# A change to a kernel

A Trainium2 kernel in Tile for eight cores. Each change is traced through the code before it is run; then its result is given, and at the end why.

## The inputs

From the reference program:

~~~python
kernel_name = 'mk_conv_seq_d1_conv_nchw512_1da565'
_drawn_inputs = setup_float32
def setup_float32(seed: int = 0):
    np.random.seed(seed)
    _w = jnp.asarray
    def _rec_inputs():
        import jax
        import jax.numpy as jnp
        _gk = jax.random.key(0)
        x = 7.22e-05 + 1 * jax.random.normal(jax.random.fold_in(_gk, 1), (16, 512, 32, 32), jnp.float32)
        return x
    x = _rec_inputs()
    def _L0_conv_setup():
        import jax, jax.numpy as jnp
        import numpy as np
        NUM_HEADS = 8
        NUM_GROUPS = 32
        EPS = 1e-05
        def group_norm(x, w, b):
            B, C, H, W = x.shape
            xg = x.reshape(B, NUM_GROUPS, -1)
            mean = xg.mean(axis=-1, keepdims=True)
            var = xg.var(axis=-1, keepdims=True)
            xg = (xg - mean) * jax.lax.rsqrt(var + EPS)
            return xg.reshape(B, C, H, W) * w[None, :, None, None] + b[None, :, None, None]
        key = jax.random.key(0)
        ks = jax.random.split(key, 3)
        B, C, H, W = (16, 512, 32, 32)
        x = jax.random.normal(ks[0], (B, C, H, W), dtype=jnp.float32)
        norm_w = jnp.ones((C,), jnp.float32)
        norm_b = jnp.zeros((C,), jnp.float32)
        qkv_w = jax.random.normal(ks[1], (3 * C, C), dtype=jnp.float32) * C ** (-0.5)
        qkv_b = jnp.zeros((3 * C,), jnp.float32)
        proj_w = jax.random.normal(ks[2], (C, C), dtype=jnp.float32) * C ** (-0.5)
        proj_b = jnp.zeros((C,), jnp.float32)
        return {'x': x, 'norm_w': norm_w, 'norm_b': norm_b, 'qkv_w': qkv_w, 'qkv_b': qkv_b, 'proj_w': proj_w, 'proj_b': proj_b}
    _L0_conv_all = _L0_conv_setup()
    _L0_conv_in = {k: v for k, v in _L0_conv_all.items() if k in ('norm_w', 'norm_b', 'qkv_w', 'qkv_b', 'proj_w', 'proj_b', )}
    del _L0_conv_all
    return {
        "x": x,
        "L0_conv_norm_w": _L0_conv_in["norm_w"],
        "L0_conv_norm_b": _L0_conv_in["norm_b"],
        "L0_conv_qkv_w": _L0_conv_in["qkv_w"],
        "L0_conv_qkv_b": _L0_conv_in["qkv_b"],
        "L0_conv_proj_w": _L0_conv_in["proj_w"],
        "L0_conv_proj_b": _L0_conv_in["proj_b"],
    }
def setup_float32(seed=0):
    import zlib
    import numpy as np
    out = dict(_drawn_inputs(seed))
    spreads = {'L0_conv_norm_w': (1.0, 0.2),
     'L0_conv_norm_b': (0.0, 0.1),
     'L0_conv_qkv_b': (0.0, 0.1),
     'L0_conv_proj_b': (0.0, 0.1)}
    factors = {}
    for name, (base, spread) in spreads.items():
        noise = np.random.default_rng([zlib.crc32(name.encode()), seed]).standard_normal(out[name].shape)
        drawn = base * np.exp(spread * noise) if base else spread * noise
        out[name] = jnp.asarray(drawn.astype(out[name].dtype))
    for name, factor in factors.items():
        out[name] = (out[name] * factor).astype(out[name].dtype)
    return out
def setup_inputs():
    return {k: jnp.asarray(v).astype(jnp.bfloat16) for k, v in setup_float32(0).items()}
~~~

## The kernel

This version passes the check below.

~~~python
import contextlib
import numpy as np
from concourse import bass, mybir
from concourse.libnrt import (
    PhysicalAddress,
    get_dma_mask_from_physical,
    logical_to_physical_core_id,
)
BF = mybir.dt.bfloat16
F32 = mybir.dt.float32
I32 = mybir.dt.int32
ALU = mybir.AluOpType
ACTF = mybir.ActivationFunctionType
ENG = mybir.EngineType
X = mybir.AxisListType.X
XY = mybir.AxisListType.XY
NB = 2
C = 512
L = 1024
NH = 8
SCALE = 0.125
EPS = 1e-5
QC = 256
SHIFT = 40.0
R_LO, R_HI = 1e-30, 1e30
def input_shard_spec():
    return {"x": (("core_a", "core_b", "hbm"), None, None, None)}
@contextlib.contextmanager
def _tile(t):
    yield t
def _route(arm):
    lg = arm.logical % 128
    rank = lg % 8
    dst = logical_to_physical_core_id(lg - rank, arm.node_id_4, trn_type="TRN2")
    return rank, PhysicalAddress.from_phys(dst), get_dma_mask_from_physical(arm.pa.phys, dst)
def kernel(tc, ins, outs):
    nc = tc.nc
    out = outs[0]
    chunks = [
        (0, 0, 512, 0, 4), (0, 512, 512, 0, 2), (0, 512, 512, 2, 4), (1, 0, 512, 0, 2),
        (1, 0, 512, 2, 4), (1, 512, 256, 0, 2), (1, 512, 256, 2, 4), (1, 768, 256, 0, 1),
        (1, 768, 256, 2, 3), (1, 768, 256, 1, 2), (1, 768, 256, 3, 4),
    ]
    nch = len(chunks)
    recv = [
        nc.dram_tensor(f"recv{j}", [8, o1 - o0, 128, n], BF)
        for j, (_, _, n, o0, o1) in enumerate(chunks * 2)
    ]
    near = range(nch - 7, nch)
    ident_np = np.eye(128, dtype=mybir.dt.np(BF))
    grp_np = np.kron(np.eye(8), np.full((16, 16), 1.0 / 16)).astype(np.float32)
    cst_np = np.concatenate([ident_np, grp_np.view(ident_np.dtype)], axis=1)
    cst_d = nc.inline_tensor(np.ascontiguousarray(cst_np), name="cst_tab")
    with (
        tc.tile_pool(name="const", bufs=1) as const,
        tc.tile_pool(name="pp", bufs=8) as ppool,
        tc.tile_pool(name="work", bufs=2) as work,
        tc.sbuf_pool(name="flags", bufs=1) as fpool,
        tc.tile_pool(name="ps_s", bufs=2, space=bass.MemoryType.PSUM) as ps_s,
        tc.tile_pool(name="ps_av", bufs=1, space=bass.MemoryType.PSUM) as ps_av,
        tc.tile_pool(name="ps_o", bufs=2, space=bass.MemoryType.PSUM) as ps_o,
        _tile(fpool.tile([128, 8, 16], F32, name="gath")) as gath,
        _tile([
            fpool.tile([128, 8, chunks[j][4] - chunks[j][3], chunks[j][2]], BF, name=f"near{j}")
            for j in near
        ]) as recv_near,
        tc.collective(
            replica_groups=[list(range(8))],
            shared_outs=[r[:] for r in recv] + [r[:] for r in recv_near] + [gath[:]],
            sems=nch + 2,
        ) as cc,
    ):
        xt = [const.tile([128, 4, L], BF, name=f"x{b}") for b in range(NB)]
        wq = const.tile([128, 12, C], BF, name="wq")
        wp = const.tile([128, 4, C], BF, name="wp")
        xv = ins["x"].rearrange("b (t p) h w -> b p t (h w)", p=128)
        wv = ins["L0_conv_qkv_w"].rearrange("(s t p) c -> p s t c", p=128, s=3)
        wq4 = wq[:].rearrange("p (s t) c -> p s t c", s=3)
        prow = const.tile([24, 128], BF, name="prow")
        cst = const.tile([128, 384], BF, name="cst")
        ident = cst[:, 0:128]
        grp = cst[:, 128:384].bitcast(F32)
        nc.sync.dma_start(out=xt[0][:, 0, :], in_=xv[0, :, 0, :])
        nc.scalar.dma_start(out=xt[0][:, 1, :], in_=xv[0, :, 1, :])
        nc.sync.dma_start(out=xt[0][:, 2, :], in_=xv[0, :, 2, :])
        nc.scalar.dma_start(out=xt[0][:, 3, :], in_=xv[0, :, 3, :])
        nc.sync.dma_start(out=cst[:], in_=cst_d[:])
        for nm, r0, nr in (
            ("L0_conv_norm_w", 12, 4),
            ("L0_conv_norm_b", 16, 4),
            ("L0_conv_qkv_b", 0, 12),
            ("L0_conv_proj_b", 20, 4),
        ):
            nc.gpsimd.dma_start(
                out=prow[r0 : r0 + nr, :], in_=ins[nm].rearrange("(r c) -> r c", c=128)
            )
        vbias = const.tile([128, C], BF, name="vbias")
        nc.gpsimd.dma_start(
            out=vbias[:], in_=ins["L0_conv_qkv_b"][2 * C : 3 * C].partition_broadcast(128)
        )
        nc.sync.dma_start(out=wq4[:, 0:2, 0, :], in_=wv[:, 0:2, 0, :])
        nc.sync.dma_start(out=wq4[:, 0:2, 1, :], in_=wv[:, 0:2, 1, :])
        nc.sync.dma_start(out=wq4[:, 0:2, 2, :], in_=wv[:, 0:2, 2, :])
        nc.sync.dma_start(out=wq4[:, 0:2, 3, :], in_=wv[:, 0:2, 3, :])
        nc.sync.dma_start(out=wq4[:, 2, :, :], in_=wv[:, 2, :, :])
        nc.sync.dma_start(out=xt[1][:], in_=xv[1])
        wpv = ins["L0_conv_proj_w"].rearrange("(i r) (t j s) -> t j r i s", r=32, j=4, s=32)
        for t in range(4):
            for j in range(4):
                nc.sync.dma_start(
                    out=wp[32 * j : 32 * j + 32, t, :].rearrange("r (i s) -> r i s", s=32),
                    in_=wpv[t, j],
                )
        warm = const.tile([128, 8], F32, name="warm")
        nc.vector.memset(warm[:], 0.0)
        nc.scalar.activation(warm[:], warm[:], ACTF.Exp)
        idle = const.tile([128, 512], BF, name="idle")
        nc.vector.memset(idle[:], 1.0)
        nhalf = const.tile([128, 4], F32, name="nhalf")
        nc.vector.memset(nhalf[:], -0.5)
        par = const.tile([128, 24], F32, name="par")
        wqT = const.tile([128, 4, 3 * C], BF, name="wqT")
        wpT = const.tile([128, 4, C], BF, name="wpT")
        hT = [const.tile([128, 4, L], BF, name=f"h{b}") for b in range(NB)]
        qT = [const.tile([128, 4, L], BF, name=f"q{b}") for b in range(NB)]
        kT = [const.tile([128, 4, L], BF, name=f"k{b}") for b in range(NB)]
        vt = [const.tile([128, 8, NH, 65], BF, name=f"v{b}") for b in range(NB)]
        on = [const.tile([128, 8, C], BF, name="on0")[:], wq[:, 0:8, :]]
        oT = hT
        rinv = [const.tile([128, 8, 4, 2], F32, name=f"rinv{b}") for b in range(NB)]
        touch = const.tile([128, 1], F32, name="touch")
        cnt = const.tile([128, NB], BF, name="cnt")
        ones = const.tile([128, 128], BF, name="ones")
        nc.gpsimd.memset(ones[:], 1.0)
        mine = const.tile([128, 16], F32, name="mine")
        pbias = par[:, 20:24]
        raw = [wp[:].rearrange("p t c -> p (t c)"), wq[:, 8:12, :].rearrange("p t c -> p (t c)")]
        used = [0, 0]
        stage = []
        for j, (b, _, nn, o0, o1) in enumerate(chunks):
            k, size = int(nn == 512), (o1 - o0) * nn
            if b == 0:
                stage.append(const.tile([128, o1 - o0, nn], BF, name=f"stage{j}"))
            else:
                flat = raw[k][:, used[k] : used[k] + size]
                stage.append(flat.rearrange("p (t n) -> p t n", t=o1 - o0))
                used[k] += size
        for b in range(NB):
            nc.gpsimd.memset(vt[b][:, :, :, 64:65], 1.0)
        def prep_params():
            ptb = first_ps[:, 1, :].bitcast(BF)
            nc.tensor.transpose(ptb[:, 0:24], prow[:], ident[0:24, 0:24])
            nc.vector.tensor_copy(par[:], ptb[:, 0:24])
        def w_transpose(src, dst, ots, eng, pt=None):
            if pt is None:
                pt = ps_o.tile([128, 512], F32, name="o")[:]
            ptb = pt.bitcast(BF).rearrange("p (t c o) -> p t c o", t=len(ots), c=4)
            for t, ot in enumerate(ots):
                for ct in range(4):
                    nc.tensor.transpose(
                        ptb[:, t, ct, :], src[:, ot, ct * 128 : ct * 128 + 128], ident
                    )
            for t, ot in enumerate(ots):
                o0 = ot * 128
                if eng == 0:
                    nc.vector.tensor_copy(dst[:, :, o0 : o0 + 128], ptb[:, t])
                else:
                    nc.scalar.copy(dst[:, :, o0 : o0 + 128], ptb[:, t])
        st = [const.tile([128, 4, 2, 6], F32, name=f"st{b}") for b in range(NB)]
        mv = [const.tile([128, 4, 2], F32, name=f"mv{b}") for b in range(NB)]
        sab = [const.tile([128, 2, 4], F32, name=f"sab{b}") for b in range(NB)]
        def gn_stats(b, t, between=None):
            for k in range(2):
                nc.vector.bn_stats(st[b][:, t, k, :], xt[b][:, t, k * 512 : k * 512 + 512])
            if between is not None:
                between()
            nc.vector.bn_aggr(mv[b][:, t, :], st[b][:, t])
            m, v = mv[b][:, t, 0:1], mv[b][:, t, 1:2]
            nc.vector.tensor_scalar(v, m, m, v, ALU.mult, ALU.add)
        def gn_stats_act(b, t):
            scr = work.tile([128, L], BF, name="scr")
            nc.scalar.activation(
                scr[:], xt[b][:, t, :], ACTF.Identity, scale=1.0 / L, accum_out=mv[b][:, t, 0:1]
            )
            nc.scalar.activation(
                scr[:], xt[b][:, t, :], ACTF.Square, scale=L**-0.5, accum_out=mv[b][:, t, 1:2]
            )
        def gn_scale(b, eng):
            pg = ps_o.tile([128, 512], F32, name="o") if b else first_ps[:, 0, :]
            nc.tensor.matmul(
                pg[:, 0:8], grp, mv[b][:].rearrange("p a b -> p (a b)"), start=True, stop=True
            )
            gm = work.tile([128, 4, 2], F32, name="gm")
            nc.vector.tensor_copy(gm[:], pg[:, 0:8].rearrange("p (a b) -> p a b", a=4))
            sq2 = work.tile([128, 4], F32, name="sq2")
            eng.tensor_tensor(sq2[:], gm[:, :, 0], gm[:, :, 0], ALU.mult)
            var = work.tile([128, 4], F32, name="var")
            if eng is nc.vector:
                eng.scalar_tensor_tensor(
                    var[:], gm[:, :, 1], EPS, sq2[:], ALU.add, ALU.subtract
                )
                w_transpose(wq, wqT, (1, 5), 1)
                prep_params()
            else:
                eng.tensor_tensor(var[:], gm[:, :, 1], sq2[:], ALU.subtract)
                eng.tensor_scalar(var[:], var[:], EPS, None, ALU.add)
            rs = work.tile([128, 4], F32, name="rs")
            nc.gpsimd.tensor_tensor(rs[:], var[:], nhalf[:], ALU.pow)
            sa, sb = sab[b][:, 0, :], sab[b][:, 1, :]
            mw = work.tile([128, 4], F32, name="mw")
            eng.tensor_tensor(mw[:], gm[:, :, 0], par[:, 12:16], ALU.mult)
            ma = work.tile([128, 4], F32, name="ma")
            eng.tensor_tensor(ma[:], rs[:], mw[:], ALU.mult)
            eng.tensor_tensor(sa, rs[:], par[:, 12:16], ALU.mult)
            eng.tensor_tensor(sb, par[:, 16:20], ma[:], ALU.subtract)
        def gn_stats_both(b, t):
            scr = work.tile([128, L], BF, name="scr")
            nc.vector.tensor_scalar(
                scr[:], xt[b][:, t, :], 1.0 / L, 0.0, ALU.mult, ALU.add,
                accum_out=mv[b][:, t, 0:1],
            )
            scr = work.tile([128, L], BF, name="scr")
            nc.scalar.activation(
                scr[:], xt[b][:, t, :], ACTF.Square, scale=L**-0.5, accum_out=mv[b][:, t, 1:2]
            )
        def gn_apply(b, t, eng, ls=slice(0, L)):
            sa, sb = sab[b][:, 0, t : t + 1], sab[b][:, 1, t : t + 1]
            if eng is nc.scalar:
                nc.scalar.activation(
                    hT[b][:, t, ls], xt[b][:, t, ls], ACTF.Identity, scale=sa, bias=sb
                )
            else:
                eng.tensor_scalar(hT[b][:, t, ls], xt[b][:, t, ls], sa, sb, ALU.mult, ALU.add)
        def qk_piece(b, ot, half, eng=0, sl=None):
            sl = sl or slice(half * 512, half * 512 + 512)
            nn = sl.stop - sl.start
            def mms(ps, ct, rr):
                return [(ps[:, 0:nn], wqT[rr, ct, ot * 128 : ot * 128 + 128], hT[b][rr, ct, sl])]
            def evict(ps, eng=eng):
                dst = (qT[b] if ot < 4 else kT[b])[:, ot % 4, sl]
                ps = ps[:, 0:nn]
                if eng == 0:
                    nc.vector.tensor_scalar(dst, ps, par[:, ot : ot + 1], None, ALU.add)
                else:
                    nc.scalar.activation(dst, ps, ACTF.Identity, bias=par[:, ot : ot + 1])
            return mms, evict
        def v_piece(b, lt):
            def mms(ps, ct, rr):
                return [(ps, hT[b][rr, ct, lt * 128 : lt * 128 + 128], wqT[rr, ct, 1024:1536])]
            def evict(ps, eng=0):
                nc.vector.tensor_tensor(
                    vt[b][:, lt, :, 0:64], ps.rearrange("p (h d) -> p h d", h=NH),
                    vbias[:].rearrange("p (h d) -> p h d", h=NH), ALU.add,
                )
            return mms, evict
        def proj_piece(j, ots):
            b, l0, n, o0, _ = chunks[j]
            def mms(ps, ct, rr):
                return [
                    (
                        ps[:, k * n : k * n + n], wpT[rr, ct, ot * 128 : ot * 128 + 128],
                        oT[b][rr, ct, l0 : l0 + n],
                    )
                    for k, ot in enumerate(ots)
                ]
            def evict(ps):
                for k, ot in enumerate(ots):
                    proj_evict(j, ot, ps[:, k * n : k * n + n])
            return mms, evict
        def proj_evict(j, ot, ps):
            b, l0, n, o0, _ = chunks[j]
            nc.vector.scalar_tensor_tensor(
                stage[j][:, ot - o0, :], ps, pbias[:, ot : ot + 1], xt[b][:, ot, l0 : l0 + n],
                ALU.add, ALU.add,
            )
        ALL = slice(0, 128)
        ROWS = (slice(0, 64), slice(64, 128))
        def whole(*pieces):
            banks = [ps_o.tile([128, 512], F32, name="o")[:] for _ in pieces]
            for ct in range(4):
                for ps, (mms, _) in zip(banks, pieces):
                    for k, (o, w, m) in enumerate(mms(ps, ct, ALL)):
                        nc.tensor.matmul(
                            o, w, m, start=ct == 0 and k == 0, stop=ct == 3, skip_group_check=True
                        )
            for ps, (_, evict) in zip(banks, pieces):
                evict(ps)
        half_last = [0, 0]
        half_done = []
        def slot(piece, some=4):
            new = old = []
            if piece is not None:
                ps = ps_o.tile([128, 512], F32, name="o")[:]
                new = [(ct, k, t) for ct in range(4) for k, t in enumerate(piece[0](ps, ct, ROWS[0]))]
            last = 0
            if half_done:
                (mms, evict), ops, ct0 = half_done.pop()
                last = min(4, ct0 + some)
                old = [
                    (ct, k, t) for ct in range(ct0, last) for k, t in enumerate(mms(ops, ct, ROWS[1]))
                ]
            for k in range(max(len(new), len(old))):
                if k < len(new):
                    ct, kk, t = new[k]
                    nc.tensor.matmul(
                        *t, start=ct == 0 and kk == 0, stop=False, skip_group_check=True
                    )
                if k < len(old):
                    ct, kk, t = old[k]
                    nc.tensor.matmul(*t, start=False, stop=ct == 3, skip_group_check=True)
            if piece is not None:
                nc.vector.tensor_copy(touch[:], ps[:, 0:1])
                half_done.append((piece, ps, 0))
            if last == 4:
                evict(ops)
            elif last:
                half_done.append(((mms, evict), ops, last))
        def pair_whole(pieces):
            ps = ps_s.tile([128, 2, 512], F32, name="s")
            for j, (mms, evict) in enumerate(pieces):
                for ct in range(4):
                    for k, (o, w, m) in enumerate(mms(ps[:, j, :], ct, ALL)):
                        nc.tensor.matmul(
                            o, w, m, start=ct == 0 and k == 0, stop=ct == 3, skip_group_check=True
                        )
            for j, (mms, evict) in enumerate(pieces):
                evict(ps[:, j, :], 0)
        def o_transpose(b, lts, cts=range(4), pool=None):
            nl, n = len(lts), len(cts)
            if pool is None:
                pt = ps_o.tile([128, 512], F32, name="o")[:]
            else:
                name = "s" if pool is ps_s else "av"
                pt = pool.tile([128, 2, 512], F32, name=name)[:, 0, :]
            ptb = pt.bitcast(BF)[:, 0 : n * nl * 128].rearrange("p (c l) -> p c l", c=n)
            for k, ct in enumerate(cts):
                for i, lt in enumerate(lts):
                    nc.tensor.transpose(
                        ptb[:, k, i * 128 : i * 128 + 128],
                        on[b][:, lt, ct * 128 : ct * 128 + 128], ident,
                    )
            nc.vector.tensor_copy(
                oT[b][:, cts[0] : cts[0] + n, lts[0] * 128 : lts[0] * 128 + nl * 128], ptb
            )
        order = [
            (0, pr, half * 512 + qc * 256, 256)
            for half in range(2) for pr in range(4) for qc in range(2)
        ]
        order += [(1, pr, qc * 256, 256) for pr in range(4) for qc in range(2)]
        order += [(1, pr, qc * 256, 256) for qc in range(2, 4) for pr in range(4)]
        units = []
        for b, pr, q0, nq in order:
            nk = 512 // nq
            units += [(b, pr, q0, nq, k0, nk) for k0 in range(0, 8, nk)]
        ends = {}
        for j, (b, l0, nn, _, _) in enumerate(chunks):
            ends[j] = 1 + max(
                i for i, u in enumerate(units) if u[0] == b and l0 <= u[2] < l0 + nn
            )
        ptiles = {}
        acc = {}
        pending = []
        def finish_units():
            while pending:
                pending.pop(0)()
        def s_unit(i):
            b, pr, q0, nq, kt0, nk = units[i]
            ps = ps_s.tile([128, 2, 512], F32, name="s")
            for kk in range(nk):
                k0 = (kt0 + kk) * 128
                for h in range(2):
                    r = slice(64 * h, 64 * h + 64)
                    nc.tensor.matmul(
                        ps[:, h, kk * nq : kk * nq + nq],
                        kT[b][r, pr, k0 : k0 + 128],
                        qT[b][r, pr, q0 : q0 + nq],
                        start=kk == 0, stop=kk == nk - 1, skip_group_check=True,
                    )
            pt = ppool.tile([128, 2, 512], BF, name="p")
            nc.scalar.activation(pt[:], ps[:], ACTF.Exp, scale=SCALE, bias=-SHIFT)
            ptiles[i] = pt
        def av_unit(i):
            b, pr, q0, nq, kt0, nk = units[i]
            nt = nq // 128
            if kt0 == 0:
                if i == n - 8 // nk:
                    acc[b, pr, q0] = ps_s.tile([128, 2, 512], F32, name="s")
                else:
                    acc[b, pr, q0] = ps_av.tile([128, 2, 512], F32, name="av")
            av = acc[b, pr, q0]
            pt = ptiles.pop(i)
            if i >= n - 16 // nk:
                av_whole(i, av, pt)
                return
            for kk in range(nk):
                kt = kt0 + kk
                for qt in range(nt):
                    for h in range(2):
                        reg = (qt * 2 + h) * 65
                        for r in range(2):
                            rr = slice(64 * r, 64 * r + 64)
                            nc.tensor.matmul(
                                av[:, r, reg : reg + 65],
                                pt[rr, h, kk * nq + qt * 128 : kk * nq + qt * 128 + 128],
                                vt[b][rr, kt, 2 * pr + h, :],
                                start=kt == 0 and qt == 0 and h == 0,
                                stop=kt == 7, skip_group_check=True,
                            )
            if kt0 + nk == 8:
                w = nt * 130
                ta = work.tile([128, 260], F32, name="ta")
                sm = work.tile([128, 2, 2, 65], F32, name="sm")
                nc.vector.tensor_copy(ta[:, 0:w], av[:, 0, 0:w])
                nc.vector.tensor_tensor(
                    sm[:].rearrange("p a b c -> p (a b c)")[:, 0:w], av[:, 1, 0:w], ta[:, 0:w],
                    ALU.add,
                )
                pending.append(lambda: normalise(b, pr, q0, nt, sm[:, 0:nt]))
        def av_whole(i, av, pt):
            b, pr, q0, nq, kt0, nk = units[i]
            nt = nq // 128
            for kk in range(nk):
                kt = kt0 + kk
                for qt in range(nt):
                    for h in range(2):
                        reg = (qt * 2 + h) * 65
                        nc.tensor.matmul(
                            av[:, 0, reg : reg + 65],
                            pt[:, h, kk * nq + qt * 128 : kk * nq + qt * 128 + 128],
                            vt[b][:, kt, 2 * pr + h, :],
                            start=kt == 0 and qt == 0 and h == 0,
                            stop=kt == 7, skip_group_check=True,
                        )
            if kt0 + nk == 8:
                sums = av[:, 0, 0 : nt * 130].rearrange("p (a b c) -> p a b c", a=nt, b=2)
                pending.append(lambda: normalise(b, pr, q0, nt, sums))
        def normalise(b, pr, q0, nt, sums):
            lt = q0 // 128
            ri = rinv[b][:, lt : lt + nt, pr, :]
            nc.vector.reciprocal(ri, sums[:, :, :, 64])
            rb = ri.unsqueeze(3).to_broadcast([128, nt, 2, 64])
            nc.vector.tensor_tensor(
                on[b][:, lt : lt + nt, pr * 128 : pr * 128 + 128].rearrange(
                    "p a (b c) -> p a b c", b=2
                ),
                sums[:, :, :, 0:64], rb, ALU.mult,
            )
        def count_safe(b):
            r = rinv[b][:].rearrange("p a b c -> p (a b c)")
            g = work.tile([128, 64], F32, name="g")
            nc.vector.tensor_scalar(g[:], r, R_LO, None, ALU.is_ge)
            nc.vector.scalar_tensor_tensor(
                g[:], r, R_HI, g[:], ALU.is_le, ALU.mult, accum_out=cnt[:, b : b + 1]
            )
        def sum_safe():
            ps = ps_s.tile([128, 2, 512], F32, name="s")[:, 0, :]
            for b in range(NB):
                nc.tensor.matmul(
                    ps[:, 0:1], ones[:], cnt[:, b : b + 1], start=b == 0, stop=b == NB - 1
                )
            nc.vector.tensor_copy(mine[:], ps[:, 0:1].to_broadcast([128, 16]))
        def guarded(b, lt, h):
            rr, pr = slice(64 * (h % 2), 64 * (h % 2) + 64), h // 2
            ps = ps_s.tile([128, 2, 512], F32, name="s")
            sv = ps[:].rearrange("p a b -> p (a b)")
            for half in range(2):
                nc.tensor.matmul(
                    ps[:, half, :], qT[b][rr, pr, lt * 128 : lt * 128 + 128],
                    kT[b][rr, pr, half * 512 : half * 512 + 512], start=True, stop=True,
                )
            m = work.tile([128, 1], F32, name="m")
            nc.vector.reduce_max(m[:], sv, axis=X)
            nc.vector.tensor_scalar(m[:], m[:], -SCALE, None, ALU.mult)
            p = ppool.tile([128, 2, 512], BF, name="p")
            pv = p[:].rearrange("p a b -> p (a b)")
            nc.scalar.activation(pv, sv, ACTF.Exp, scale=SCALE, bias=m[:])
            pt = ppool.tile([128, 2, 512], BF, name="p")
            for half in range(2):
                po = ps_o.tile([128, 512], F32, name="o")
                pob = po[:].bitcast(BF)[:, 0:512]
                for k in range(4):
                    k0 = half * 512 + k * 128
                    nc.tensor.transpose(pob[:, k * 128 : k * 128 + 128], pv[:, k0 : k0 + 128], ident)
                nc.vector.tensor_copy(pt[:, half, :], pob)
            av = ps_av.tile([128, 2, 512], F32, name="av")
            for k in range(8):
                nc.tensor.matmul(
                    av[:, 0, 0:65], pt[:, k // 4, k % 4 * 128 : k % 4 * 128 + 128],
                    vt[b][:, k, h, :], start=k == 0, stop=k == 7,
                )
            ri = work.tile([128, 1], F32, name="ri")
            nc.vector.reciprocal(ri[:], av[:, 0, 64:65])
            nc.vector.tensor_scalar(
                on[b][:, lt, h * 64 : h * 64 + 64], av[:, 0, 0:64], ri[:], None, ALU.mult
            )
        work_items = []
        def add(rel, due, cost, fn):
            work_items.append((rel, due, cost, fn))
        QKV, PROJ, LATE, OTHER = range(4)
        for pr in range(1, 4):
            use = 8 * pr
            early = 4 if pr == 1 else 6
            add(0, use - early, QKV, qk_piece(0, 4 + pr, 0))
            add(0, use - early, QKV, qk_piece(0, pr, 0))
            if pr == 1:
                add(0, use - early + 2, OTHER, lambda: whole(qk_piece(0, 5, 1)))
            else:
                add(0, use - early + 2, QKV, qk_piece(0, 4 + pr, 1))
        for pr in range(4):
            add(0, 26 + 8 * pr, QKV, qk_piece(0, pr, 1))
        for pr in range(4):
            use = 64 + 8 * pr
            add(20, use - 6, QKV, qk_piece(1, 4 + pr, 0))
            add(20, use - 6, QKV, qk_piece(1, pr, 0))
            add(20, use - 4, QKV, qk_piece(1, 4 + pr, 1))
            add(20, 90 + 4 * pr, QKV, qk_piece(1, pr, 1))
        for lt in range(8):
            add(20, 64 + lt // 4 * 2, QKV, v_piece(1, lt))
        for j, (b, l0, nn, o0, o1) in enumerate(chunks[:-4]):
            rel = ends[j] + 2
            due = (58, 80, 84, 112, 112, 124, 124)[j]
            lts = range(l0 // 128, (l0 + nn) // 128)
            if b == 0:
                parts = [(16, range(2)), (0, range(2, 4))]
            elif nn == 512:
                parts = [(16, range(2)), (8, range(2, 3)), (0, range(3, 4))]
            else:
                parts = [(4, range(3)), (0, range(3, 4))]
            for early, cts in parts if o0 == 0 else ():
                add(
                    rel - early, due - 8 - early, OTHER,
                    lambda b=b, lts=lts, cts=cts: o_transpose(b, lts, cts),
                )
            step = 512 // nn
            for ot in range(o0, o1, step):
                piece = proj_piece(j, range(ot, ot + step))
                if b == 0:
                    add(rel, due, PROJ, piece)
                elif nn == 512:
                    add(rel, due, LATE, piece)
                else:
                    add(rel, due, OTHER, lambda piece=piece: whole(piece))
        b_last, l_last, n_last, _, _ = chunks[-1]
        lts_last = range(l_last // 128, (l_last + n_last) // 128)
        add(122, 124, OTHER, lambda: o_transpose(b_last, lts_last, range(2)))
        work_items.sort(key=lambda e: e[1])
        n = len(units)
        LAG = 4
        def run(e):
            work_items.remove(e)
            if e[2] == OTHER:
                e[3]()
            else:
                slot(e[3])
                half_last[:] = e[2], e[1]
        XS = (4, 6)
        def attention():
            for i in range(0, n + LAG, 2):
                if i < n:
                    s_unit(i)
                    if i in XS:
                        two = [e for e in work_items if e[0] <= i + 2 - LAG and e[2] == QKV][:2]
                        for e in two:
                            work_items.remove(e)
                        pair_whole([e[3] for e in two])
                    if i == n - 2:
                        av_unit(n - 6)
                        av_unit(n - 5)
                        finish_units()
                    s_unit(i + 1)
                if i == 64 + LAG:
                    count_safe(0)
                if i == 0:
                    wt = ps_av.tile([128, 2, 512], F32, name="av")
                    w_transpose(wq, wqT, (10, 11), 0, wt[:, 0, :])
                if i == 0:
                    whole(qk_piece(0, 0, 0, 1, slice(256, 512)))
                    whole(qk_piece(0, 4, 1))
                for t in {0: (0, 1), 2: (2,)}.get(i, ()):
                    gn_stats_act(1, t)
                if i < LAG:
                    for lt in range(2 * i, 2 * i + 4):
                        whole(v_piece(0, lt))
                        if lt == 5:
                            gn_stats(1, 3)
                    continue
                if i >= n:
                    break
                if i == n - 2:
                    continue
                av_unit(i - LAG)
                av_unit(i + 1 - LAG)
                if i == LAG:
                    gn_scale(1, nc.gpsimd)
                    for t in range(4):
                        gn_apply(1, t, nc.gpsimd)
                ready = [e for e in work_items if e[0] <= i + 2 - LAG]
                if ready:
                    run(ready[0])
                elif half_done and (half_last[0] == LATE or i >= half_last[1] + 2):
                    slot(None, 2)
                finish_units()
                if 8 <= i < 16:
                    nc.vector.transpose(wpT[:, i // 2 - 4, :], wp[:, i // 2 - 4, :])
            finish_units()
            while work_items:
                run(work_items[0])
            if half_done:
                slot(None)
            last_chunk()
        last_acc = []
        def last_proj(cts):
            ls = slice(l_last, l_last + n_last)
            if not last_acc:
                for k in range(2):
                    ps = ps_o.tile([128, 512], F32, name="o")
                    last_acc.extend(ps[:, h * n_last : (h + 1) * n_last] for h in range(2))
            for ct in cts:
                for ot in (0, 2, 1, 3):
                    if ct < 4:
                        w, m = wpT[:, ct, ot * 128 : ot * 128 + 128], oT[b_last][:, ct, ls]
                    else:
                        w, m = ident, xt[b_last][:, ot, ls]
                    nc.tensor.matmul(
                        last_acc[ot], w, m, start=ct == 0 and ot % 2 == 0, stop=ct == 3,
                        skip_group_check=True,
                    )
        def last_chunk():
            av_unit(n - 4)
            av_unit(n - 3)
            last_proj((0,))
            o_transpose(b_last, lts_last, range(2, 3), ps_s)
            av_unit(n - 2)
            av_unit(n - 1)
            last_proj((1,))
            finish_units()
            count_safe(1)
            last_proj((2,))
            o_transpose(b_last, lts_last, range(3, 4), ps_av)
            last_proj((4,))
            sum_safe()
            last_proj((3,))
            for k, ot in enumerate((0, 2, 1, 3)):
                dst, bias = stage[nch - 4 + k][:, 0, :], pbias[:, ot : ot + 1]
                if ot < 2:
                    nc.vector.tensor_scalar(dst, last_acc[ot], bias, None, ALU.add)
                else:
                    nc.scalar.activation(dst, last_acc[ot], ACTF.Identity, bias=bias)
        with tc.manual_schedule(engines={ENG.PE, ENG.Activation, ENG.DVE}):
            wake = ps_av.tile([128, 2, 512], F32, name="av")
            for k in range(14):
                nc.tensor.matmul(wake[:, 0, :], idle[:, 0:128], idle[:], start=True, stop=True)
            gn_stats_act(0, 1)
            gn_stats(0, 0)
            gn_stats(0, 2, lambda: gn_stats_both(0, 3))
            w_transpose(wq, wqT, (0, 4), 1)
            first_ps = ps_s.tile([128, 2, 512], F32, name="s")
            gn_scale(0, nc.vector)
            w_transpose(wq, wqT, (2, 6), 1)
            for t in range(4):
                gn_apply(0, t, nc.vector, slice(0, 512))
            w_transpose(wq, wqT, (3, 7), 1, ps_s.tile([128, 2, 512], F32, name="s")[:, 0, :])
            whole(qk_piece(0, 4, 0, 1), qk_piece(0, 0, 0, 0, slice(0, 256)))
            wv = ps_av.tile([128, 2, 512], F32, name="av")
            w_transpose(wq, wqT, (8, 9), 0, wv[:, 0, :])
            for t in range(4):
                gn_apply(0, t, nc.vector, slice(512, L))
            attention()
        total = sum(
            bin(get_dma_mask_from_physical(
                logical_to_physical_core_id(r, 0, trn_type="TRN2"),
                logical_to_physical_core_id(0, 0, trn_type="TRN2"),
            )).count("1")
            for r in range(1, 8)
        )
        def dst_view(r0, r1, b, l0, n, o0, o1):
            o = out.rearrange("(r b) c h w -> b r c (h w)", b=2)
            v = o[b, r0:r1, o0 * 128 : o1 * 128, l0 : l0 + n]
            return v if r0 else v.rearrange("r (t p) n -> p (r t) n", p=128)
        def deliver(js, again=False):
            for arm in tc.SwitchCoreId([ENG.Pool, ENG.SP], n=256):
                rank, dst, mask = _route(arm)
                if rank == 0 and js[0] == 0 and not again:
                    cc.wait_entry_barrier(synchronizes=[r[:] for r in recv + recv_near])
                for j in js:
                    chunk = chunks[j]
                    jj = j + nch if again else j
                    if rank == 0:
                        for k in (j,) if j < nch - 4 else range(j, nch) if j == nch - 4 else ():
                            nc.sync.dma_start(out=dst_view(0, 1, *chunks[k]), in_=stage[k][:])
                        if jj in near:
                            src = recv_near[jj - near[0]]
                            cc.wait_inc(cc.sems[jj], total, acquire=[src[:]])
                            for t in range(chunk[4] - chunk[3]):
                                b, l0, n, o0, _ = chunk
                                nc.sync.dma_start(
                                    out=dst_view(1, 8, b, l0, n, o0 + t, o0 + t + 1).rearrange(
                                        "r p n -> p r n"
                                    ),
                                    in_=src[:, 1:8, t, :],
                                )
                            continue
                        if not again:
                            cc.wait_inc(cc.sems[jj], total, acquire=[recv[jj][:]])
                        elif j == 0:
                            cc.wait_inc(
                                cc.sems[nch], total * nch, acquire=[r[:] for r in recv[nch:]]
                            )
                        nc.sync.dma_start(
                            out=dst_view(1, 8, *chunk),
                            in_=recv[jj][1:8].rearrange("r t p n -> r (t p) n"),
                        )
                    else:
                        cc.remote_dma(
                            recv_near[jj - near[0]][:, rank] if jj in near
                            else recv[jj][rank].rearrange("t p n -> p t n"), stage[j][:],
                            remote_sem=cc.sems[min(jj, nch)], pid=dst.pnc, routing_id=dst.rid,
                            dma_engine_mask=mask,
                        )
        deliver(range(nch - 4))
        cc.remote_dma_broadcast_einops(
            gath[:], mine[:], remote_sem=cc.sems[nch + 1], repeat="R p f -> S p R f"
        )
        deliver(range(nch - 4, nch))
        cc.wait_inc(cc.sems[nch + 1], 16, acquire=[gath[:]])
        unsafe = const.tile([128, 8], F32, name="unsafe")
        nunsafe = const.tile([128, 1], F32, name="nunsafe")
        nunsafe_i = const.tile([128, 1], I32, name="nunsafe_i")
        nc.vector.tensor_scalar(unsafe[:], gath[:, :, 0], 128.0 * 64 * NB, None, ALU.not_equal)
        nc.vector.reduce_sum(nunsafe[:], unsafe[:], axis=X)
        nc.vector.tensor_copy(nunsafe_i[:], nunsafe[:])
        flag = nc.values_load(nunsafe_i[0:1, 0:1], min_val=0, max_val=8)
        with tc.If(flag > 0):
            for b in range(NB):
                for lt in range(8):
                    for h in range(NH):
                        guarded(b, lt, h)
                    o_transpose(b, (lt,))
            for j, (_, _, _, o0, o1) in enumerate(chunks):
                for ot in range(o0, o1):
                    whole(proj_piece(j, (ot,)))
            deliver(range(nch), True)
~~~

## The check

Each version is built for the chip and then run in the instruction-level simulator with its race detector on. The run must end, and the outputs must be finite and agree with the reference within bounds. A version can fail by a data race, a semaphore race, a deadlock, NaN or inf, wrong values, a read of memory that it has not written, or a refusal by the build. The simulator fills memory that was never written with NaN and refuses most reads of bytes that still belong to an earlier tile. Tile gives a tile its slot at its first write; tiles of one tag take their slots in the order in which the code first writes them, while other ready work may be reordered; a deadlock over slots is found when the kernel is built.

## Change 1, to the kernel above

~~~diff
--- before.py
+++ after.py
@@ -285,6 +285,18 @@
                         )
             for ps, (_, evict) in zip(banks, pieces):
                 evict(ps)
+        def part(held, piece, cts):
+            mms, evict = piece
+            if not held:
+                held.append(ps_o.tile([128, 512], F32, name="o")[:])
+            ps = held[0]
+            for ct in cts:
+                for k, (o, w, m) in enumerate(mms(ps, ct, ALL)):
+                    nc.tensor.matmul(
+                        o, w, m, start=ct == 0 and k == 0, stop=ct == 3, skip_group_check=True
+                    )
+            if cts[-1] == 3:
+                evict(ps)
         half_last = [0, 0]
         half_done = []
         def slot(piece, some=4):
@@ -493,6 +505,7 @@
             nc.vector.tensor_scalar(
                 on[b][:, lt, h * 64 : h * 64 + 64], av[:, 0, 0:64], ri[:], None, ALU.mult
             )
+        split = []
         work_items = []
         def add(rel, due, cost, fn):
             work_items.append((rel, due, cost, fn))
@@ -539,7 +552,11 @@
                 elif nn == 512:
                     add(rel, due, LATE, piece)
                 else:
-                    add(rel, due, OTHER, lambda piece=piece: whole(piece))
+                    split.append((piece, []))
+        (pa, ha), (pb, hb) = split
+        add(rel - 2, due - 10, OTHER, lambda: part(ha, pa, range(3)))
+        add(rel + 2, due, OTHER, lambda: (part(ha, pa, (3,)), part(hb, pb, range(3))))
+        add(rel + 4, due, OTHER, lambda: part(hb, pb, (3,)))
         b_last, l_last, n_last, _, _ = chunks[-1]
         lts_last = range(l_last // 128, (l_last + n_last) // 128)
         add(122, 124, OTHER, lambda: o_transpose(b_last, lts_last, range(2)))
~~~

### Trace

1. The diff, hunk by hunk.
 - Hunk 1 adds `part(held, piece, cts)`. It takes one `ps_o` tile, tag `o`, at its first call, issues the given `ct` matmuls into it, and evicts only when `cts[-1] == 3`.
 - Hunk 2 adds `split = []`.
 - Hunk 3a replaces `whole(piece)` for chunks with `nn` = 256 by `split.append((piece, []))`.
 - Hunk 3b unpacks two pairs from `split` and queues three OTHER items. They touch pool `ps_o` (`bufs=2`), `wpT`, `oT[1]` columns 512:768, and `stage[5]` and `stage[6]`. No semaphore or remote transfer changes.

2. Does the unpacking fit? `chunks[:-4]` is j = 0..6. Only j = 5 `(1,512,256,0,2)` and j = 6 `(1,512,256,2,4)` have `nn` = 256. Here `step = 512 // 256 = 2`, so each gives one piece: `range(0,2)` and `range(2,4)`. `split` has length 2. The lambdas read `ha, pa, hb, pb`, which are assigned once, so late binding is harmless.

3. Numbers for `rel` and `due` after the loop. `order` has 16 entries for b = 0 and 16 for b = 1, four units each, so `n` = 128. Rows 512..767 of b = 1 are units 96..111, so `ends[5] = ends[6] = 112`. Hence `rel` = 114 and `due` = 124. The items near the end are:
 - o_transpose cts 0..2: rel 110, due 112.
 - part 1 (`ha`, cts 0..2): rel 112, due 114.
 - o_transpose ct 3: rel 114, due 116.
 - part 2 (`ha` ct 3, `hb` cts 0..2): rel 116, due 124.
 - part 3 (`hb` ct 3): rel 118, due 124.
 - last o_transpose: rel 122, due 124.

4. Is `oT[1]` written before each part reads it? Part 1 reads ct 0..2, and the transpose for these sorts first by due and release. Part 2 reads ct 3 for `pa` and ct 0..2 for `pb`, after the due-116 transpose. Part 3 follows part 2 by insertion order at equal due. The data order holds.

5. Are the flags right in a held bank? `pa` writes columns 0:256 and 256:512 of one bank. Only `ct == 0 and k == 0` starts. The second column group finds its bits clear and overwrites, as the Trainium skill's PSUM page describes for two groups with disjoint columns. The bank belongs to that tile alone while it is held. This closes.

6. The remaining question is how many `o` tiles live at once, since `ps_o` has two slots. Another long holder is `half_done`: `slot(piece)` issues only the ROWS[0] half and keeps `ps` in `half_done` until a later `slot` finishes ROWS[1] and calls `evict(ops)`. Could `half_done` still hold a bank when part 1 takes its own?

7. The LATE items come from j = 3 and 4. Rows 0..511 of b = 1 are units 64..95, so `ends` = 96, `rel` = 98 and due 112. There are four pieces, two per chunk. Their third transpose has rel 98 and due 104, so it precedes them. `ready` needs `e[0] <= i - 2`, so the first i for all five is 100.

8. Could a backlog alter this? Items run one per even i from 4, plus two extra through `pair_whole` at i = 4 and 6. Thirteen items with rel 0 are available, and 13 are run through i = 20. The rest before the b = 1 projections are 24 items with rel 20 plus 12 for chunks 0..2. Those 36, with carry-over accounted for, fit in i = 22..92. The transposes with rel 82 and 90 then fit in i = 94 and 96. The rel-98 transpose runs at i = 100.

9. The trips that follow:
 - i = 102, 104, 106, 108: the four LATE slots. Each finishes the previous half and leaves its own, so after 108 `half_done` holds the fourth piece with `ct0` = 0.
 - i = 110: nothing is ready (rel 110 exceeds 108). `half_last[0] == LATE`, so `slot(None, 2)` runs: `last = min(4, 0 + 2) = 2`. No evict occurs; the piece is pushed back with 2.
 - i = 112: the cts 0..2 transpose is ready. It uses the second `o` slot and frees it after its copy.
 - i = 114: before the change rel 114 exceeded 112, nothing was ready, and the `elif` called `slot(None, 2)`, which reached ct 4 and evicted. Now part 1 has rel 112 and is ready, so `run(ready[0])` takes it and the `elif` is skipped.

10. State after i = 114: one `o` slot belongs to the fourth LATE piece, with cts 2 and 3 of ROWS[1] and its evict still to be issued. The other belongs to `ha[0]`, whose ct 3 matmuls and evict wait for part 2. `ps_o` is full.

11. At i = 116 the ready item with the lowest due is o_transpose ct 3 (rel 114, due 116). Its call passes no pool, so `pt = ps_o.tile([128, 512], F32, name="o")[:]` asks for a third live `o` tile at the first `nc.tensor.transpose`. Can either holder be released before that?
 - `ha[0]` is released only after `part(ha, pa, (3,))`, at i = 118 or later, and that reads `oT[1]` ct 3, which this very transpose produces.
 - The LATE tile is released only by a later `slot`. Parts 2 and 3 take i = 118 and 120, so the next `slot(None, 2)` comes at i = 122.

 Both lie after the transpose in code order.

12. Could the scheduler move the release ahead? The whole section is inside `tc.manual_schedule(engines={ENG.PE, ENG.Activation, ENG.DVE})`, which names PE. The finishing matmuls and the transposes are all on PE, and their evictions are on DVE. Tiles of tag `o` are also first written in code order. With PE kept in code order, the transpose waits for a slot that only later PE work can free.

13. Does the count survive a mistake in step 8? More backlog moves the LATE slots later but never ends them earlier. At due 112 they sort before the j = 5 transpose by insertion, and only an idle trip or another `slot` finishes the last one. From the last slot to the due-116 transpose there is at most one idle trip (i = 110), which does two of four cts. The half stays open on every variant. The schedule is static Python, so this is no matter of timing.

14. The other places, briefly. Part 2 would hold `hb` while evicting `ha`, two slots at most, but it is not reached. The guarded path still uses `whole(proj_piece(...))` and is untouched. `stage[5]` and `stage[6]` would still be written by the same `proj_evict` on DVE. `deliver` is unaltered.

15. Weighing: operands, flags and data order close. The fault is certain: an unfinished LATE half and `ha` fill both `o` slots, and the ct 3 transpose on PE needs a third ahead of the work that would free either. The forecast is a slot deadlock, found when the kernel is built, ahead of any run.

Verdict before the run: it deadlocks (chance of passing: 4 in 100).

### Result

The version deadlocked.

~~~text
concourse.bass_interp.DeadlockException: Deadlock detected!
Tile o_3872 (needed by I-3873, InstMatmult from kernel.py::350) is waiting for a slot of tag 'o' (without tag= or offset=, a tile's tag is its name) of pool 'ps_o' (bufs=2); all of that tag's slots are held by o_3646, o_3816.
If the tiles on a line above must be live at the same time, raise bufs= for their tag or give some of them another tag.
Core 0, ins I-3874, InstMatmult from kernel.py::350 deadlocked waiting for instruction I-3873, InstMatmult from kernel.py::350 to start in instruction I-3874
Core 0, ins I-3875, InstTensorCopy from kernel.py::354 deadlocked waiting for instruction I-3874, InstMatmult from kernel.py::350 to complete in instruction I-3875
Core 0, ins I-3875, InstTensorCopy from kernel.py::354 deadlocked waiting for instruction I-3873, InstMatmult from kernel.py::350 to complete in instruction I-3875
Core 0, ins I-3877, InstMatmult from kernel.py::385 deadlocked waiting for instruction I-3874, InstMatmult from kernel.py::350 to start in instruction I-3877
Core 0, ins I-3878, InstMatmult from kernel.py::385 deadlocked waiting for instruction I-3877, InstMatmult from kernel.py::385 to start in instruction I-3878
Core 0, ins I-3879, InstMatmult from kernel.py::385 deadlocked waiting for instruction I-3878, InstMatmult from kernel.py::385 to start in instruction I-3879
Core 0, ins I-3880, InstMatmult from kernel.py::385 deadlocked waiting for instruction I-3878, InstMatmult from /opt
~~~

## Trying a fix

Steps 10 and 11 found this fault: tile o_3872 is the ct 3 transpose's bank, while o_3646 (the fourth LATE piece) and o_3816 (`ha`) hold both `ps_o` slots. A repair must finish the half before `part` takes its bank; the later transpose feeds `ha`'s own last step.

~~~diff
--- before.py
+++ after.py
@@ -289,4 +289,6 @@
             mms, evict = piece
             if not held:
+                if half_done:
+                    slot(None)
                 held.append(ps_o.tile([128, 512], F32, name="o")[:])
             ps = held[0]
~~~

At i = 114 `slot(None)` issues cts 2 and 3 of the open half and evicts it, so `ha` holds one slot and the transpose at i = 116 gets the other. At i = 118 `ha` and `hb` fill both, and `hb` ends at i = 120, before the transpose at i = 124 and the two banks of `last_proj`. The four skipped-over matmuls keep their order and flags. The remaining risk is a fault past i = 116 that the deadlock hid. Chance of passing: 93 in 100.

The patched version passed the check.

The run confirms that closing the open half lets the tiles of tag `o` fit in two slots; the patched version was not run on a chip. The patch cures the fault and keeps all three parts of the change: i = 114 now closes the half and then runs part 1. "The four skipped-over matmuls" is false: cts 2 and 3 leave two. "must finish the half before `part` takes its bank" is too strict: before the transpose's bank suffices.

## Why change 1 failed

The rule that decides is the slot rule: `bufs=2` gives tag `o` two slots, a slot is free only after its tile's last use, and PE keeps code order here. In the passing kernel the idle trips protected these lines: with nothing ready at i = 110 and i = 114, `slot(None, 2)` ran twice and closed the fourth LATE piece before the ct 3 transpose asked for a bank.

On a chip. The build stops while the instructions are being ordered, so no program exists and nothing reaches a chip.

The trace in hindsight. The forecast was right. Steps 9 to 11 decided it: the half left at two cts, the skipped `elif` at i = 114, and the third `o` tile at i = 116.

Step 8 is false where it fits the 36 items in "i = 22..92", and so also in "The transposes with rel 82 and 90 then fit in i = 94 and 96". Its 13 items run through i = 20 are also not the thirteen with rel 0: the transpose with rel 18 and due 34 runs at i = 20, and the rel-0 piece due 50 at i = 22. Sorted by due (88 and 96), the two transposes run at i = 86 and 92, ahead of the pieces due 98 and 102, which take 94 and 96. The total through 96 is unchanged, so the later trips stand.

Step 12 took `tc.manual_schedule` to keep PE in code order; the message's chain of matmuls waiting to start agrees. The patched version passed, so no second fault was hidden from the check.

To carry over. When a new work item holds a tile across trips, list every tile of that tag already held across trips, and check whether the new item fills an idle trip that used to release one.
